# A change to a kernel

A Trainium2 kernel in Tile for eight cores. Each change is traced through the code before it is run; then its result is given, and at the end why.

## The inputs

From the reference program:

~~~python
kernel_name = 'mk_prb_d2_jaxref_r8_f9c1cd'
~~~

The reference program's inputs, by name, type and shape, before any split over the cores:

~~~text
L0_attn_x: bfloat16 [32, 256, 128]
L0_attn_Wq: bfloat16 [128, 128]
L0_attn_bq: bfloat16 [128]
L0_attn_Wdown: bfloat16 [128, 32]
L0_attn_bdown: bfloat16 [32]
L0_attn_Wup: bfloat16 [32, 256]
L0_attn_bup: bfloat16 [256]
L0_attn_Wout: bfloat16 [128, 128]
L0_attn_bout: bfloat16 [128]
L0_ffn_W_gate: bfloat16 [128, 8]
L0_ffn_W_in: bfloat16 [8, 128, 512]
L0_ffn_b_in: bfloat16 [8, 512]
L0_ffn_W_out: bfloat16 [8, 512, 128]
L0_ffn_b_out: bfloat16 [8, 128]
L1_attn_W_in: bfloat16 [128, 384]
L1_attn_b_in: bfloat16 [384]
L1_attn_k0: bfloat16 [1, 128, 128]
L1_attn_k1: bfloat16 [1, 128, 128]
L1_attn_gamma: bfloat16 [128]
L1_attn_beta: bfloat16 [128]
L1_attn_W_out: bfloat16 [128, 128]
L1_attn_b_out: bfloat16 [128]
L1_ffn_gate_w: bfloat16 [8, 128]
L1_ffn_w1: bfloat16 [8, 128, 512]
L1_ffn_b1: bfloat16 [8, 512]
L1_ffn_w2: bfloat16 [8, 512, 128]
L1_ffn_b2: bfloat16 [8, 128]
~~~

## The kernel

This version passes the check below.

~~~python
from contextlib import ExitStack
import ml_dtypes
import numpy as np
import concourse.bass as bass
import concourse.tile as tile
from concourse import mybir
F32 = mybir.dt.float32
BF = mybir.dt.bfloat16
ACT = mybir.ActivationFunctionType
ALU = mybir.AluOpType
AX = mybir.AxisListType
P = 128
NT = 8
NE = 8
EPS = 1e-5
def input_shard_spec():
    return {"L0_attn_x": (("core_a", "core_b", "hbm"), None, None)}
def _dft_tables():
    n = 512
    t = np.arange(256)[:, None].astype(np.float64)
    f = np.arange(256)[None, :].astype(np.float64)
    ang = 2 * np.pi * t * f / n
    alt = (-1.0) ** np.arange(256)
    fa = np.cos(ang)
    fb = -np.sin(ang)
    fb[:, 0] = alt
    fwd = np.concatenate([fa, fb], axis=1)
    ia = 2.0 / n * np.cos(ang)
    ia[:, 0] = 1.0 / n
    ib = -2.0 / n * np.sin(ang)
    ib[:, 0] = alt / n
    inv = np.concatenate([ia, ib], axis=1).T
    fwd2 = fwd.reshape(128, 2, 512)
    fwdk = fwd[:128].reshape(128, 1, 512)
    inv2 = inv.reshape(4, 128, 128, 2).transpose(1, 0, 3, 2)
    return (
        np.concatenate([fwd2.reshape(128, -1), fwdk.reshape(128, -1), inv2.reshape(128, -1)], axis=1)
        .astype(ml_dtypes.bfloat16)
    )
def kernel(tc: tile.TileContext, ins: dict, outs: list) -> None:
    nc = tc.nc
    dft_d = nc.inline_tensor(_dft_tables(), name="dfttab")
    hs_np = np.zeros((P, 16), np.float32)
    hs_np[np.arange(P), np.arange(P) // 8] = 1.0
    cst_d = nc.inline_tensor(np.concatenate([np.eye(P), hs_np], axis=1).astype(ml_dtypes.bfloat16), name="csttab")
    kd = nc.dram_tensor("kd", [2, P, 512], BF)
    with ExitStack() as ctx:
        const = ctx.enter_context(tc.tile_pool(name="const", bufs=1))
        work = ctx.enter_context(tc.tile_pool(name="work", bufs=2))
        big = ctx.enter_context(tc.tile_pool(name="big", bufs=1))
        hpool = ctx.enter_context(tc.tile_pool(name="hp", bufs=3))
        pup = ctx.enter_context(tc.tile_pool(name="pup", bufs=3, space=bass.MemoryType.PSUM))
        pdn = ctx.enter_context(tc.tile_pool(name="pdn", bufs=2, space=bass.MemoryType.PSUM))
        pms = ctx.enter_context(tc.tile_pool(name="pms", bufs=3, space=bass.MemoryType.PSUM))
        x_sb = const.tile([P, NT, P], BF, name="x_sb")
        xr = ins["L0_attn_x"][:, :, :].rearrange("b (p k) d -> p b (k d)", k=2)
        xsv = x_sb[:].rearrange("p (b k) d -> p b (k d)", k=2)
        nc.sync.dma_start(out=xsv[:, 0:2], in_=xr[:, 0:2])
        cst = const.tile([P, P + 16], BF, name="cst")
        nc.scalar.dma_start(out=cst[:], in_=cst_d[:, :])
        identb = cst[:, 0:P]
        hsum = cst[:, P:P + 16]
        wg0 = const.tile([P, NE], BF, name="wg0")
        wq = const.tile([P, P], BF, name="wq")
        wdn = const.tile([P, 32], BF, name="wdn")
        wup = const.tile([32, 256], BF, name="wup")
        wout = const.tile([P, P], BF, name="wout")
        win0 = const.tile([P, NE, 512], BF, tag="w0a", name="win0")
        wou0 = const.tile([P, NE, 4, P], BF, tag="w0b", name="wou0")
        win1 = const.tile([P, NE, 512], BF, name="win1")
        wou1 = const.tile([P, NE, 4, P], BF, name="wou1")
        def load_experts(eng, lo, hi, win, wou, wi_d, wo_d):
            eng.dma_start(out=win[:, lo:hi], in_=wi_d[lo:hi].rearrange("e d m -> d e m"))
            eng.dma_start(
                out=wou[:, lo:hi].rearrange("p e c d -> p e (c d)"),
                in_=wo_d[lo:hi].rearrange("e (p c) d -> p e (c d)", c=4),
            )
        brw = const.tile([16, 512], BF, name="brw")
        NR = 13
        rows = const.tile([NR, P], BF, name="rows")
        nc.vector.memset(rows[:], 0.0)
        nc.scalar.dma_start(out=brw[0:8], in_=ins["L0_ffn_b_in"][:, :])
        load_experts(nc.scalar, 0, 1, win0, wou0, ins["L0_ffn_W_in"], ins["L0_ffn_W_out"])
        nc.sync.dma_start(out=wdn[:], in_=ins["L0_attn_Wdown"][:, :])
        nc.sync.dma_start(out=wup[:], in_=ins["L0_attn_Wup"][:, :])
        nc.sync.dma_start(out=rows[12:13, 0:32], in_=ins["L0_attn_bdown"][None, :])
        nc.sync.dma_start(out=rows[8:9], in_=ins["L0_attn_bq"][None, :])
        nc.sync.dma_start(out=wq[:], in_=ins["L0_attn_Wq"][:, :])
        nc.sync.dma_start(out=wg0[:], in_=ins["L0_ffn_W_gate"][:, :])
        nc.sync.dma_start(out=xsv[:, 2:4], in_=xr[:, 2:4])
        nc.scalar.dma_start(out=brw[8:16], in_=ins["L1_ffn_b1"][:, :])
        nc.scalar.dma_start(out=rows[0:8], in_=ins["L1_ffn_gate_w"][:, :])
        nc.scalar.dma_start(out=rows[10:11], in_=ins["L1_attn_gamma"][None, :])
        nc.scalar.dma_start(out=rows[11:12], in_=ins["L1_attn_beta"][None, :])
        bvr = const.tile([1, 256], BF, name="bvr")
        nc.sync.dma_start(out=bvr[:], in_=ins["L0_attn_bup"][None, :])
        load_experts(nc.sync, 1, 2, win0, wou0, ins["L0_ffn_W_in"], ins["L0_ffn_W_out"])
        for e in (2, 4, 6):
            load_experts(nc.sync, e, e + 2, win0, wou0, ins["L0_ffn_W_in"], ins["L0_ffn_W_out"])
        nc.sync.dma_start(out=wout[:], in_=ins["L0_attn_Wout"][:, :])
        bo0 = const.tile([9, P], BF, name="bo0")
        nc.sync.dma_start(out=bo0[0:8], in_=ins["L0_ffn_b_out"][:, :])
        nc.sync.dma_start(out=bo0[8:9], in_=ins["L0_attn_bout"][None, :])
        def late_loads():
            nc.sync.dma_start(out=bo1[0:8], in_=ins["L1_ffn_b2"][:, :])
            nc.sync.dma_start(out=bo1[8:9], in_=ins["L1_attn_b_out"][None, :])
            nc.sync.dma_start(out=kk[:, 0], in_=ins["L1_attn_k0"][0])
            nc.sync.dma_start(out=kk[:, 1], in_=ins["L1_attn_k1"][0])
            nc.sync.dma_start(out=wi1[:], in_=ins["L1_attn_W_in"][:, :])
            nc.sync.dma_start(out=bi1[:], in_=ins["L1_attn_b_in"][None, :])
            nc.sync.dma_start(out=wo1[:], in_=ins["L1_attn_W_out"][:, :])
            nc.sync.dma_start(out=dft[:], in_=dft_d[:, :])
            for q in range(4):
                load_experts(nc.sync, 2 * q, 2 * q + 2, win1, wou1, ins["L1_ffn_w1"], ins["L1_ffn_w2"])
        bo1 = const.tile([9, P], BF, name="bo1")
        kk = const.tile([P, 2, P], BF, name="kk")
        wi1 = const.tile([P, 384], BF, name="wi1")
        bi1 = const.tile([1, 384], BF, name="bi1")
        wo1 = const.tile([P, P], BF, name="wo1")
        dft = const.tile([P, 2560], BF, name="dft")
        fwd = dft[:, 0:1024].rearrange("p (k f) -> p k f", k=2)
        fwdk = dft[:, 1024:1536]
        inv = dft[:, 1536:2560].rearrange("p (m k t) -> p m k t", m=4, k=2)
        identf = const.tile([P, P], F32, name="identf_s")
        nc.vector.tensor_copy(identf[:], identb)
        ones = const.tile([1, P], BF, name="ones")
        nc.vector.memset(ones[:], 1.0)
        negh = const.tile([P, NT], F32, name="negh")
        nc.gpsimd.memset(negh[:], -0.5)
        def psm(shape, dt=F32):
            return pms.tile(shape, dt, tag="ms", name="ms")
        def rstd(var_ap, n, tag):
            r = work.tile([P, n], F32, tag="rstd" + tag, name="rstd")
            ve = work.tile([P, n], F32, tag="ve" + tag, name="ve")
            nc.vector.tensor_scalar(ve[:], var_ap, EPS, None, ALU.add)
            nc.gpsimd.tensor_tensor(r[:], ve[:], negh[:, 0:n], ALU.pow)
            return r
        def layernorm(src, tag):
            st = work.tile([P, 4, 6], F32, tag="st" + tag, name="st")
            mv = work.tile([P, 4, 2], F32, tag="mv" + tag, name="mv")
            for t in range(4):
                nc.vector.bn_stats(st[:, t], src[:, t])
                nc.vector.bn_aggr(mv[:, t], st[:, t])
            r = rstd(mv[:, :, 1], 4, tag)
            xn = big.tile([P, 4, P], F32, tag="xn" + tag, name="xn", bufs=2)
            for t in range(4):
                nc.vector.tensor_scalar(xn[:, t], src[:, t], mv[:, t, 0:1], r[:, t:t + 1], ALU.subtract, ALU.mult)
            return xn, mv, r
        def transpose_hilo(xn, tag):
            pt = psm([P, 4, P])
            for t in range(4):
                nc.tensor.transpose(pt[:, t], xn[:, t], identf[:])
            hi = big.tile([P, 4 * P], BF, tag="hi" + tag, name="hi", bufs=2)
            lo = big.tile([P, 4 * P], BF, tag="lo" + tag, name="lo", bufs=2)
            nc.scalar.copy(hi[:], pt[:].rearrange("p a b -> p (a b)"))
            nc.vector.tensor_tensor(lo[:], pt[:].rearrange("p a b -> p (a b)"), hi[:], ALU.subtract)
            return hi, lo
        def gate(hi, lo, wg, tag):
            pl = psm([P, 4, NE])
            for t in range(4):
                sl = slice(t * P, (t + 1) * P)
                nc.tensor.matmul(pl[:, t], hi[:, sl], wg, start=True, stop=False)
                nc.tensor.matmul(pl[:, t], lo[:, sl], wg, start=False, stop=True)
            lg = work.tile([P, 4, NE], F32, tag="lg" + tag, name="lg")
            nc.vector.tensor_copy(lg[:], pl[:])
            m8 = work.tile([P, 4, 8], F32, tag="m8" + tag, name="m8")
            for t in range(4):
                nc.vector.max(m8[:, t], lg[:, t])
            df = work.tile([P, 4], F32, tag="df" + tag, name="df")
            nc.vector.tensor_tensor(df[:], m8[:, :, 0], m8[:, :, 1], ALU.subtract)
            th = work.tile([P, 4], F32, tag="th" + tag, name="th")
            nc.scalar.activation(th[:], df[:], ACT.Tanh, scale=0.5)
            w2 = work.tile([P, 4], F32, tag="w2" + tag, name="w2")
            nc.vector.tensor_scalar(w2[:], th[:], -0.5, 0.5, ALU.mult, ALU.add)
            eq = work.tile([P, 4, NE], F32, tag="eq" + tag, name="eq")
            ge = work.tile([P, 4, NE], F32, tag="ge" + tag, name="ge")
            b8 = lambda ap: ap.unsqueeze(2).to_broadcast([P, 4, NE])
            nc.vector.tensor_tensor(eq[:], lg[:], b8(m8[:, :, 0]), ALU.is_equal)
            nc.vector.tensor_tensor(ge[:], lg[:], b8(m8[:, :, 1]), ALU.is_ge)
            nc.vector.tensor_tensor(eq[:], eq[:], b8(th[:]), ALU.mult)
            nc.vector.tensor_tensor(ge[:], ge[:], b8(w2[:]), ALU.mult)
            c = work.tile([P, 4, 9], F32, tag="c" + tag, name="c")
            nc.vector.memset(c[:, :, 8:9], 1.0)
            nc.vector.tensor_tensor(c[:, :, 0:8], eq[:], ge[:], ALU.add)
            pc = psm([9, 4, P])
            for t in range(4):
                nc.tensor.transpose(pc[:, t], c[:, t], identf[:])
            cT = work.tile([9, 4 * P], BF, tag="cT" + tag, name="cT")
            nc.scalar.copy(cT[:], pc[:].rearrange("p a b -> p (a b)"))
            return c, cT
        def moe(hi, c, win, wou, layer, base, last=None, extra=None):
            acc = base
            for e in range(NE):
                h = hpool.tile([P, 4, 512], BF, tag="h", name="h")
                wv = win[:, e].rearrange("d (m c) -> d c m", c=4)
                for ch in range(4):
                    pu = pup.tile([P, 512], F32, tag="up", name="pu")
                    nc.tensor.matmul(pu[:], wv[:, ch], hi[:], start=True, stop=True)
                    nc.scalar.activation(h[:, ch], pu[:], ACT.Gelu, bias=bcol[:, ch, 8 * layer + e:8 * layer + e + 1])
                py = pdn.tile([P, 4, P], F32, tag="dn", name="py")
                for t in range(4):
                    for ch in range(4):
                        nc.tensor.matmul(py[:, t], h[:, ch, t * P:(t + 1) * P], wou[:, e, ch], start=(ch == 0), stop=(ch == 3))
                if last is not None and e == NE - 1:
                    pre = big.tile([P, 4, P], F32, tag="pre", name="pre")
                    nc.vector.tensor_tensor(pre[:], acc[:], extra[:], ALU.add)
                    acc = pre
                    for t in range(4):
                        nc.vector.scalar_tensor_tensor(last[:, t], py[:, t], c[:, t, e:e + 1], acc[:, t], ALU.mult, ALU.add)
                    return None
                z = work.tile([P, 4, P], BF, tag="z", name="z", bufs=3)
                nc.vector.tensor_tensor(z[:], py[:], c[:, :, e:e + 1].to_broadcast([P, 4, P]), ALU.mult)
                nacc = big.tile([P, 4, P], F32, tag="acc", name="acc", bufs=4)
                nc.gpsimd.tensor_tensor(nacc[:], acc if e == 0 else acc[:], z[:], ALU.add)
                acc = nacc
            return acc
        pbc = psm([P, 4, 16], BF)
        bcol = const.tile([P, 4, 16], F32, name="bcol")
        bv4 = brw[:].rearrange("e (m c) -> e c m", c=4)
        for ch in range(4):
            nc.tensor.transpose(pbc[:, ch], bv4[:, ch], identb[0:16, 0:16])
        nc.vector.tensor_copy(bcol[:], pbc[:])
        pr = psm([P, NR], BF)
        nc.tensor.transpose(pr[:, 0:NR], rows[:], identb[0:NR, 0:NR])
        cols = const.tile([P, NR], F32, name="cols")
        nc.vector.tensor_copy(cols[:], pr[:])
        wg1 = const.tile([P, NE], BF, name="wg1")
        nc.vector.tensor_copy(wg1[:], pr[:, 0:8])
        beta_b = const.tile([P, 1], BF, name="beta_b")
        nc.vector.tensor_copy(beta_b[:], pr[:, 11:12])
        kbias = const.tile([P, 1], F32, name="kbias")
        wupk = const.tile([32, P], BF, name="wupk")
        wupv = const.tile([32, P], BF, name="wupv")
        bvp = const.tile([1, P], BF, name="bvp")
        bkp = const.tile([1, P], BF, name="bkp")
        nc.vector.tensor_copy(bkp[:].rearrange("l (d h) -> l d h", d=8), bvr[:].rearrange("l (h two d) -> l two d h", two=2, d=8)[:, 0])
        nc.vector.tensor_copy(wupk[:].rearrange("l (d h) -> l d h", d=8), wup[:].rearrange("l (h two d) -> l two d h", two=2, d=8)[:, 0])
        nc.vector.tensor_copy(wupv[:].rearrange("l (d h) -> l d h", d=8), wup[:].rearrange("l (h two d) -> l two d h", two=2, d=8)[:, 1])
        nc.vector.tensor_copy(bvp[:].rearrange("l (d h) -> l d h", d=8), bvr[:].rearrange("l (h two d) -> l two d h", two=2, d=8)[:, 1])
        pkb = psm([P, 1])
        nc.tensor.matmul(pkb[:], bkp[:], ones[:, 0:1], start=True, stop=True)
        nc.vector.tensor_copy(kbias[:], pkb[:])
        L0 = []
        for hf in range(2):
            xh = x_sb[:, 4 * hf:4 * hf + 4]
            xn, mv, r = layernorm(xh, "a")
            hi, lo = transpose_hilo(xn, "a")
            c, cT = gate(hi, lo, wg0[:], "a")
            pl = psm([32, 512])
            nc.tensor.matmul(pl[:], wdn[:], hi[:], start=True, stop=True)
            latT = work.tile([32, 512], BF, tag="latT", name="latT")
            nc.scalar.activation(latT[:], pl[:], ACT.Identity, bias=cols[0:32, 12:13])
            pk = psm([P, 512])
            nc.tensor.matmul(pk[:], wupk[:], latT[:], start=True, stop=True)
            kT = work.tile([P, 512], BF, tag="kT", name="kT")
            nc.scalar.activation(kT[:], pk[:], ACT.Identity, bias=kbias[:])
            nc.sync.dma_start(out=kd[hf], in_=kT[:])
            ks = []
            for g in range(0, 16, 4):
                kg = big.tile([P, 4, 512], BF, tag="ks", name="ks", bufs=5)
                ks.append(kg)
                base = kd[hf, g:g + 4]
                src = bass.AP(base.tensor, base.offset, [[0, 16], [16 * 512, 8], [1, 4 * 512]])
                nc.sync.dma_start(out=kg[:].rearrange("p g t -> p (g t)"), in_=src)
            pq = psm([P, 512])
            nc.tensor.matmul(pq[:], wq[:], hi[:], start=True, stop=True)
            qT = work.tile([P, 512], BF, tag="qT", name="qT")
            nc.scalar.activation(qT[:], pq[:], ACT.Identity, bias=cols[:, 8:9])
            pv = psm([P, 4, P])
            for t in range(4):
                nc.tensor.matmul(pv[:, t], latT[:, t * P:(t + 1) * P], wupv[:], start=True, stop=False)
                nc.tensor.matmul(pv[:, t], ones[:], bvp[:], start=False, stop=True)
            vt = work.tile([P, 4, P], BF, tag="vt", name="vt")
            nc.scalar.copy(vt[:], pv[:])
            for kg in ks:
                nc.vector.tensor_tensor(kg[:], kg[:], qT[:].unsqueeze(1).to_broadcast([P, 4, 512]), ALU.mult)
            sc = work.tile([P, 4, 16, 16], F32, tag="sc", name="sc", bufs=1)
            for t2 in range(2):
                ps = psm([P, 2, 16, 16])
                for tt in range(2):
                    t = 2 * t2 + tt
                    for g in range(16):
                        nc.tensor.matmul(ps[:, tt, g], ks[g // 4][:, g % 4, t * P:(t + 1) * P], hsum, start=True, stop=True)
                psv = ps[:].rearrange("p t g h -> p t h g")
                mx = work.tile([P, 2, 16], F32, tag="mx", name="mx")
                nc.vector.tensor_reduce(mx[:], psv, AX.X, ALU.max)
                nc.vector.tensor_tensor(sc[:, 2 * t2:2 * t2 + 2], psv, mx[:].unsqueeze(3).to_broadcast([P, 2, 16, 16]), ALU.subtract)
            ex = work.tile([P, 4, 16, 16], BF, tag="ex", name="ex")
            nc.scalar.activation(ex[:], sc[:], ACT.Exp, scale=float(1.0 / np.sqrt(8.0)))
            sm = work.tile([P, 4, 16], F32, tag="sm", name="sm")
            nc.vector.tensor_reduce(sm[:], ex[:], AX.X, ALU.add)
            rc = work.tile([P, 4, 16], F32, tag="rc", name="rc")
            nc.vector.reciprocal(rc[:], sm[:])
            t4 = work.tile([P, 4, P, 4], BF, tag="t4", name="t4", bufs=1)
            for t in range(4):
                pd = big.tile([P, 16, 8, 16], BF, tag="pd", name="pd", bufs=2)
                nc.vector.tensor_tensor(
                    pd[:],
                    ex[:, t].unsqueeze(2).to_broadcast([P, 16, 8, 16]),
                    vt[:, t].rearrange("p (d g) -> p d g", g=16).unsqueeze(1).to_broadcast([P, 16, 8, 16]),
                    ALU.mult,
                )
                pf = pd[:].rearrange("p h d g -> p (h d) g")
                t8 = work.tile([P, P, 8], BF, tag="t8", name="t8")
                nc.vector.tensor_tensor(t8[:], pf[:, :, 0:8], pf[:, :, 8:16], ALU.add)
                nc.vector.tensor_tensor(t4[:, t], t8[:, :, 0:4], t8[:, :, 4:8], ALU.add)
            t4 = t4[:].rearrange("p t c g -> p (t c) g")
            t2_ = work.tile([P, 512, 2], BF, tag="t2", name="t2", bufs=1)
            nc.vector.tensor_tensor(t2_[:], t4[:, :, 0:2], t4[:, :, 2:4], ALU.add)
            t1_ = work.tile([P, 512], F32, tag="t1", name="t1", bufs=1)
            nc.vector.tensor_tensor(t1_[:], t2_[:, :, 0], t2_[:, :, 1], ALU.add)
            ob = work.tile([P, 4, P], BF, tag="ob", name="ob")
            nc.vector.tensor_tensor(
                ob[:].rearrange("p t (h d) -> p (t h) d", d=8),
                t1_[:].rearrange("p (a d) -> p a d", d=8),
                rc[:].rearrange("p t h -> p (t h)").unsqueeze(2).to_broadcast([P, 64, 8]),
                ALU.mult,
            )
            po = psm([P, 4, P], BF)
            for t in range(4):
                nc.tensor.transpose(po[:, t], ob[:, t], identb)
            oT = work.tile([P, 512], BF, tag="oT", name="oT")
            nc.scalar.copy(oT[:], po[:].rearrange("p a b -> p (a b)"))
            pa = psm([P, 4, P])
            for t in range(4):
                sl = slice(t * P, (t + 1) * P)
                nc.tensor.matmul(pa[:, t], cT[:, sl], bo0[:], start=True, stop=False)
                nc.tensor.matmul(pa[:, t], oT[:, sl], wout[:], start=False, stop=True)
            att_o = big.tile([P, 4, P], F32, tag="att_o", name="att_o", bufs=2)
            nc.scalar.copy(att_o[:], pa[:])
            acc = moe(hi, c, win0, wou0, 0, xh)
            x1 = big.tile([P, 4, P], F32, tag="x1", name="x1", bufs=2)
            nc.vector.tensor_tensor(x1[:], att_o[:], acc[:], ALU.add)
            L0.append(x1)
            if hf == 0:
                late_loads()
        wig = const.tile([P, 384], BF, name="wig")
        nc.vector.tensor_scalar(wig[:], wi1[:], cols[:, 10:11], None, ALU.mult)
        pb = psm([1, 384])
        nc.tensor.matmul(pb[:], beta_b[:], wi1[:], start=True, stop=True)
        brow = const.tile([1, 384], BF, name="brow")
        nc.vector.tensor_tensor(brow[:], pb[:], bi1[:], ALU.add)
        pbb = psm([P, 384])
        nc.tensor.matmul(pbb[:], ones[:], brow[:], start=True, stop=True)
        bb = const.tile([P, 384], F32, name="bb")
        nc.scalar.copy(bb[:], pbb[:])
        CT = const.tile([P, 2, 4, 2, P], BF, name="CT")
        for i in range(2):
            pk = psm([P, P], BF)
            nc.tensor.transpose(pk[:], kk[:, i], identb)
            kT_ = work.tile([P, P], BF, tag="kTt", name="kTt")
            nc.scalar.copy(kT_[:], pk[:])
            pf = psm([P, 4, P])
            for m in range(4):
                nc.tensor.matmul(pf[:, m], fwdk[:, m * P:(m + 1) * P], kT_[:], start=True, stop=True)
            nc.scalar.copy(CT[:, i, 0], pf[:, 0:2])
            nc.scalar.copy(CT[:, i, 3], pf[:, 0:2])
            nc.scalar.copy(CT[:, i, 2], pf[:, 2:4])
            nc.vector.tensor_scalar(CT[:, i, 1], pf[:, 2:4], -1.0, None, ALU.mult)
            nc.vector.tensor_copy(CT[0:1, i, 3, 0], pf[0:1, 2])
            nc.vector.memset(CT[0:1, i, 1, 0], 0.0)
            nc.vector.memset(CT[0:1, i, 2, 0], 0.0)
        def conv(src, i):
            ab = work.tile([P, 4, 256], BF, tag="cab", name="cab")
            for m2 in range(2):
                pf = psm([P, 2, 256])
                for mm in range(2):
                    m = 2 * m2 + mm
                    for k in range(2):
                        nc.tensor.matmul(pf[:, mm], fwd[:, k, m * P:(m + 1) * P], src[:, k], start=(k == 0), stop=(k == 1))
                nc.scalar.copy(ab[:, 2 * m2:2 * m2 + 2], pf[:])
            y = work.tile([P, 4, 256], BF, tag="cy", name="cy")
            t1 = work.tile([P, 2, 256], BF, tag="ct1", name="ct1")
            v4 = lambda ap: ap.rearrange("p k (b d) -> p k b d", b=2)
            cb = lambda j: CT[:, i, j].unsqueeze(2).to_broadcast([P, 2, 2, P])
            for o, (ja, jb) in enumerate(((0, 1), (2, 3))):
                yo = y[:, 2 * o:2 * o + 2]
                nc.vector.tensor_tensor(v4(yo), v4(ab[:, 0:2]), cb(ja), ALU.mult)
                nc.vector.tensor_tensor(v4(t1[:]), v4(ab[:, 2:4]), cb(jb), ALU.mult)
                nc.vector.tensor_tensor(yo, yo, t1[:], ALU.add)
            po = psm([P, 2, 256])
            for k in range(2):
                for m in range(4):
                    nc.tensor.matmul(po[:, k], inv[:, m, k], y[:, m], start=(m == 0), stop=(m == 3))
            return po
        every = [const.tile([P, 8, 512], BF, tag="w0" + "ab"[i], name="every%d" % i) for i in range(2)]
        mine = const.tile([P, 2, 4, P], BF, name="mine")
        ov = outs[0][:, :, :].rearrange("(r b) (p k) d -> p r b (k d)", r=8, k=2)
        coll = tc.collective(replica_groups=[list(range(8))], shared_outs=[every[0][:], every[1][:]], sems=2)
        cc = coll.__enter__()
        for hf in range(2):
            x1 = L0[hf]
            xn, mv, r1 = layernorm(x1, "b")
            hi, lo = transpose_hilo(xn, "b")
            c, cT = gate(hi, lo, wg1[:], "b")
            v2 = work.tile([P, 4], F32, tag="v2", name="v2")
            nc.vector.tensor_tensor(v2[:], r1[:], r1[:], ALU.mult)
            nc.vector.tensor_tensor(v2[:], v2[:], mv[:, :, 1], ALU.mult)
            r2 = rstd(v2[:], 4, "b2")
            pj = big.tile([P, 3, 2, 2, P], BF, tag="pj", name="pj")
            for t in range(4):
                pp = psm([P, 384])
                nc.tensor.matmul(pp[:], hi[:, t * P:(t + 1) * P], wig[:], start=True, stop=True)
                nc.vector.scalar_tensor_tensor(pj[:, :, t % 2, t // 2], pp[:].rearrange("p (w d) -> p w d", w=3), r2[:, t:t + 1], bb[:].rearrange("p (w d) -> p w d", w=3), ALU.mult, ALU.add)
            f2 = lambda w: pj[:, w].rearrange("p k b d -> p k (b d)")
            y1 = conv(f2(0), 0)
            z1 = work.tile([P, 2, 256], BF, tag="z1", name="z1")
            nc.vector.tensor_tensor(z1[:], y1[:], f2(1), ALU.mult)
            y2 = conv(z1[:], 1)
            z2 = work.tile([P, 2, 256], BF, tag="z2", name="z2")
            nc.vector.tensor_tensor(z2[:], y2[:], f2(2), ALU.mult)
            pz = psm([P, 4, P], BF)
            for t in range(4):
                nc.tensor.transpose(pz[:, t], z2[:, t % 2, (t // 2) * P:(t // 2 + 1) * P], identb)
            zT = work.tile([P, 512], BF, tag="zT", name="zT")
            nc.scalar.copy(zT[:], pz[:].rearrange("p a b -> p (a b)"))
            pa = psm([P, 4, P])
            for t in range(4):
                sl = slice(t * P, (t + 1) * P)
                nc.tensor.matmul(pa[:, t], cT[:, sl], bo1[:], start=True, stop=False)
                nc.tensor.matmul(pa[:, t], zT[:, sl], wo1[:], start=False, stop=True)
            xs = big.tile([P, 4, P], F32, tag="xs", name="xs")
            nc.gpsimd.tensor_tensor(xs[:], x1[:], xn[:], ALU.add)
            accB = big.tile([P, 4, P], F32, tag="accB", name="accB")
            nc.scalar.copy(accB[:], pa[:])
            moe(hi, c, win1, wou1, 1, xs[:], last=mine[:, hf], extra=accB)
            cc.remote_dma_broadcast_einops(every[hf][:], mine[:, hf].rearrange("p t d -> p (t d)"), remote_sem=cc.sems[hf], repeat="R p f -> S p R f")
            cc.wait_inc(cc.sems[hf], 16, acquire=[every[hf][:]])
            for b in range(2):
                for r2_ in range(2):
                    eng = nc.sync if r2_ else nc.scalar
                    eng.dma_start(out=ov[:, 4 * r2_:4 * r2_ + 4, 2 * hf + b], in_=every[hf][:, 4 * r2_:4 * r2_ + 4].rearrange("p r (b f) -> p r b f", b=2)[:, :, b])
        coll.__exit__(None, None, None)
~~~

## The check

Each version is built for the chip and then run in the instruction-level simulator with its race detector on. The run must end, and the outputs must be finite and agree with the reference within bounds. A version can fail by a data race, a semaphore race, a deadlock, NaN or inf, wrong values, a read of memory that it has not written, or a refusal by the build. The simulator fills memory that was never written with NaN and refuses most reads of bytes that still belong to an earlier tile. Tile gives a tile its slot at its first write; tiles of one tag take their slots in the order in which the code first writes them, while other ready work may be reordered; a deadlock over slots is found when the kernel is built.

## Change 1, to the kernel above

~~~diff
--- before.py
+++ after.py
@@ -81,13 +81,13 @@
         nc.vector.memset(rows[:], 0.0)
         nc.scalar.dma_start(out=brw[0:8], in_=ins["L0_ffn_b_in"][:, :])
         load_experts(nc.scalar, 0, 1, win0, wou0, ins["L0_ffn_W_in"], ins["L0_ffn_W_out"])
+        nc.sync.dma_start(out=xsv[:, 2:4], in_=xr[:, 2:4])
         nc.sync.dma_start(out=wdn[:], in_=ins["L0_attn_Wdown"][:, :])
         nc.sync.dma_start(out=wup[:], in_=ins["L0_attn_Wup"][:, :])
         nc.sync.dma_start(out=rows[12:13, 0:32], in_=ins["L0_attn_bdown"][None, :])
         nc.sync.dma_start(out=rows[8:9], in_=ins["L0_attn_bq"][None, :])
         nc.sync.dma_start(out=wq[:], in_=ins["L0_attn_Wq"][:, :])
         nc.sync.dma_start(out=wg0[:], in_=ins["L0_ffn_W_gate"][:, :])
-        nc.sync.dma_start(out=xsv[:, 2:4], in_=xr[:, 2:4])
         nc.scalar.dma_start(out=brw[8:16], in_=ins["L1_ffn_b1"][:, :])
         nc.scalar.dma_start(out=rows[0:8], in_=ins["L1_ffn_gate_w"][:, :])
         nc.scalar.dma_start(out=rows[10:11], in_=ins["L1_attn_gamma"][None, :])
@@ -188,32 +188,29 @@
             cT = work.tile([9, 4 * P], BF, tag="cT" + tag, name="cT")
             nc.scalar.copy(cT[:], pc[:].rearrange("p a b -> p (a b)"))
             return c, cT
-        def moe(hi, c, win, wou, layer, base, last=None, extra=None):
-            acc = base
-            for e in range(NE):
-                h = hpool.tile([P, 4, 512], BF, tag="h", name="h")
-                wv = win[:, e].rearrange("d (m c) -> d c m", c=4)
+        def expert(st, e, win, wou, layer):
+            hi, c = st["hi"], st["c"]
+            h = hpool.tile([P, 4, 512], BF, tag="h", name="h")
+            wv = win[:, e].rearrange("d (m c) -> d c m", c=4)
+            for ch in range(4):
+                pu = pup.tile([P, 512], F32, tag="up", name="pu")
+                nc.tensor.matmul(pu[:], wv[:, ch], hi[:], start=True, stop=True)
+                nc.scalar.activation(h[:, ch], pu[:], ACT.Gelu, bias=bcol[:, ch, 8 * layer + e:8 * layer + e + 1])
+            py = pdn.tile([P, 4, P], F32, tag="dn", name="py")
+            for t in range(4):
                 for ch in range(4):
-                    pu = pup.tile([P, 512], F32, tag="up", name="pu")
-                    nc.tensor.matmul(pu[:], wv[:, ch], hi[:], start=True, stop=True)
-                    nc.scalar.activation(h[:, ch], pu[:], ACT.Gelu, bias=bcol[:, ch, 8 * layer + e:8 * layer + e + 1])
-                py = pdn.tile([P, 4, P], F32, tag="dn", name="py")
+                    nc.tensor.matmul(py[:, t], h[:, ch, t * P:(t + 1) * P], wou[:, e, ch], start=(ch == 0), stop=(ch == 3))
+            if layer == 1 and e == NE - 1:
+                pre = big.tile([P, 4, P], F32, tag="pre", name="pre")
+                nc.vector.tensor_tensor(pre[:], st["acc"], st["att"][:], ALU.add)
                 for t in range(4):
-                    for ch in range(4):
-                        nc.tensor.matmul(py[:, t], h[:, ch, t * P:(t + 1) * P], wou[:, e, ch], start=(ch == 0), stop=(ch == 3))
-                if last is not None and e == NE - 1:
-                    pre = big.tile([P, 4, P], F32, tag="pre", name="pre")
-                    nc.vector.tensor_tensor(pre[:], acc[:], extra[:], ALU.add)
-                    acc = pre
-                    for t in range(4):
-                        nc.vector.scalar_tensor_tensor(last[:, t], py[:, t], c[:, t, e:e + 1], acc[:, t], ALU.mult, ALU.add)
-                    return None
-                z = work.tile([P, 4, P], BF, tag="z", name="z", bufs=3)
-                nc.vector.tensor_tensor(z[:], py[:], c[:, :, e:e + 1].to_broadcast([P, 4, P]), ALU.mult)
-                nacc = big.tile([P, 4, P], F32, tag="acc", name="acc", bufs=4)
-                nc.gpsimd.tensor_tensor(nacc[:], acc if e == 0 else acc[:], z[:], ALU.add)
-                acc = nacc
-            return acc
+                    nc.vector.scalar_tensor_tensor(st["out"][:, t], py[:, t], c[:, t, e:e + 1], pre[:, t], ALU.mult, ALU.add)
+                return
+            z = work.tile([P, 4, P], BF, tag="z", name="z", bufs=3)
+            nc.vector.tensor_tensor(z[:], py[:], c[:, :, e:e + 1].to_broadcast([P, 4, P]), ALU.mult)
+            nacc = big.tile([P, 4, P], F32, tag="acc", name="acc", bufs=4)
+            nc.gpsimd.tensor_tensor(nacc[:], st["acc"], z[:], ALU.add)
+            st["acc"] = nacc[:]
         pbc = psm([P, 4, 16], BF)
         bcol = const.tile([P, 4, 16], F32, name="bcol")
         bv4 = brw[:].rearrange("e (m c) -> e c m", c=4)
@@ -240,12 +237,18 @@
         pkb = psm([P, 1])
         nc.tensor.matmul(pkb[:], bkp[:], ones[:, 0:1], start=True, stop=True)
         nc.vector.tensor_copy(kbias[:], pkb[:])
-        L0 = []
-        for hf in range(2):
+        S0 = [dict(), dict()]
+        S1 = [dict(), dict()]
+        def ln0(hf):
             xh = x_sb[:, 4 * hf:4 * hf + 4]
             xn, mv, r = layernorm(xh, "a")
             hi, lo = transpose_hilo(xn, "a")
-            c, cT = gate(hi, lo, wg0[:], "a")
+            S0[hf].update(xh=xh, hi=hi, lo=lo, acc=xh)
+        def gate0(hf):
+            st = S0[hf]
+            st["c"], st["cT"] = gate(st["hi"], st["lo"], wg0[:], "a")
+        def proj_k(hf):
+            hi = S0[hf]["hi"]
             pl = psm([32, 512])
             nc.tensor.matmul(pl[:], wdn[:], hi[:], start=True, stop=True)
             latT = work.tile([32, 512], BF, tag="latT", name="latT")
@@ -262,6 +265,9 @@
                 base = kd[hf, g:g + 4]
                 src = bass.AP(base.tensor, base.offset, [[0, 16], [16 * 512, 8], [1, 4 * 512]])
                 nc.sync.dma_start(out=kg[:].rearrange("p g t -> p (g t)"), in_=src)
+            S0[hf].update(ks=ks, latT=latT)
+        def proj_qv(hf):
+            hi, latT = S0[hf]["hi"], S0[hf]["latT"]
             pq = psm([P, 512])
             nc.tensor.matmul(pq[:], wq[:], hi[:], start=True, stop=True)
             qT = work.tile([P, 512], BF, tag="qT", name="qT")
@@ -272,6 +278,9 @@
                 nc.tensor.matmul(pv[:, t], ones[:], bvp[:], start=False, stop=True)
             vt = work.tile([P, 4, P], BF, tag="vt", name="vt")
             nc.scalar.copy(vt[:], pv[:])
+            S0[hf].update(qT=qT, vt=vt)
+        def scores(hf):
+            ks, qT = S0[hf]["ks"], S0[hf]["qT"]
             for kg in ks:
                 nc.vector.tensor_tensor(kg[:], kg[:], qT[:].unsqueeze(1).to_broadcast([P, 4, 512]), ALU.mult)
             sc = work.tile([P, 4, 16, 16], F32, tag="sc", name="sc", bufs=1)
@@ -291,6 +300,9 @@
             nc.vector.tensor_reduce(sm[:], ex[:], AX.X, ALU.add)
             rc = work.tile([P, 4, 16], F32, tag="rc", name="rc")
             nc.vector.reciprocal(rc[:], sm[:])
+            S0[hf].update(ex=ex, rc=rc)
+        def attend(hf):
+            ex, rc, vt, cT = (S0[hf][k] for k in ("ex", "rc", "vt", "cT"))
             t4 = work.tile([P, 4, P, 4], BF, tag="t4", name="t4", bufs=1)
             for t in range(4):
                 pd = big.tile([P, 16, 8, 16], BF, tag="pd", name="pd", bufs=2)
@@ -328,38 +340,44 @@
                 nc.tensor.matmul(pa[:, t], oT[:, sl], wout[:], start=False, stop=True)
             att_o = big.tile([P, 4, P], F32, tag="att_o", name="att_o", bufs=2)
             nc.scalar.copy(att_o[:], pa[:])
-            acc = moe(hi, c, win0, wou0, 0, xh)
+            S0[hf]["att"] = att_o
+        def finish0(hf):
             x1 = big.tile([P, 4, P], F32, tag="x1", name="x1", bufs=2)
-            nc.vector.tensor_tensor(x1[:], att_o[:], acc[:], ALU.add)
-            L0.append(x1)
-            if hf == 0:
-                late_loads()
+            nc.vector.tensor_tensor(x1[:], S0[hf]["att"][:], S0[hf]["acc"], ALU.add)
+            S1[hf]["x1"] = x1
+        def moe0(hf, lo, hi):
+            for e in range(lo, hi):
+                expert(S0[hf], e, win0, wou0, 0)
+        def moe1(hf, lo, hi):
+            for e in range(lo, hi):
+                expert(S1[hf], e, win1, wou1, 1)
         wig = const.tile([P, 384], BF, name="wig")
-        nc.vector.tensor_scalar(wig[:], wi1[:], cols[:, 10:11], None, ALU.mult)
-        pb = psm([1, 384])
-        nc.tensor.matmul(pb[:], beta_b[:], wi1[:], start=True, stop=True)
         brow = const.tile([1, 384], BF, name="brow")
-        nc.vector.tensor_tensor(brow[:], pb[:], bi1[:], ALU.add)
-        pbb = psm([P, 384])
-        nc.tensor.matmul(pbb[:], ones[:], brow[:], start=True, stop=True)
         bb = const.tile([P, 384], F32, name="bb")
-        nc.scalar.copy(bb[:], pbb[:])
         CT = const.tile([P, 2, 4, 2, P], BF, name="CT")
-        for i in range(2):
-            pk = psm([P, P], BF)
-            nc.tensor.transpose(pk[:], kk[:, i], identb)
-            kT_ = work.tile([P, P], BF, tag="kTt", name="kTt")
-            nc.scalar.copy(kT_[:], pk[:])
-            pf = psm([P, 4, P])
-            for m in range(4):
-                nc.tensor.matmul(pf[:, m], fwdk[:, m * P:(m + 1) * P], kT_[:], start=True, stop=True)
-            nc.scalar.copy(CT[:, i, 0], pf[:, 0:2])
-            nc.scalar.copy(CT[:, i, 3], pf[:, 0:2])
-            nc.scalar.copy(CT[:, i, 2], pf[:, 2:4])
-            nc.vector.tensor_scalar(CT[:, i, 1], pf[:, 2:4], -1.0, None, ALU.mult)
-            nc.vector.tensor_copy(CT[0:1, i, 3, 0], pf[0:1, 2])
-            nc.vector.memset(CT[0:1, i, 1, 0], 0.0)
-            nc.vector.memset(CT[0:1, i, 2, 0], 0.0)
+        def setup1():
+            nc.vector.tensor_scalar(wig[:], wi1[:], cols[:, 10:11], None, ALU.mult)
+            pb = psm([1, 384])
+            nc.tensor.matmul(pb[:], beta_b[:], wi1[:], start=True, stop=True)
+            nc.vector.tensor_tensor(brow[:], pb[:], bi1[:], ALU.add)
+            pbb = psm([P, 384])
+            nc.tensor.matmul(pbb[:], ones[:], brow[:], start=True, stop=True)
+            nc.scalar.copy(bb[:], pbb[:])
+            for i in range(2):
+                pk = psm([P, P], BF)
+                nc.tensor.transpose(pk[:], kk[:, i], identb)
+                kT_ = work.tile([P, P], BF, tag="kTt", name="kTt")
+                nc.scalar.copy(kT_[:], pk[:])
+                pf = psm([P, 4, P])
+                for m in range(4):
+                    nc.tensor.matmul(pf[:, m], fwdk[:, m * P:(m + 1) * P], kT_[:], start=True, stop=True)
+                nc.scalar.copy(CT[:, i, 0], pf[:, 0:2])
+                nc.scalar.copy(CT[:, i, 3], pf[:, 0:2])
+                nc.scalar.copy(CT[:, i, 2], pf[:, 2:4])
+                nc.vector.tensor_scalar(CT[:, i, 1], pf[:, 2:4], -1.0, None, ALU.mult)
+                nc.vector.tensor_copy(CT[0:1, i, 3, 0], pf[0:1, 2])
+                nc.vector.memset(CT[0:1, i, 1, 0], 0.0)
+                nc.vector.memset(CT[0:1, i, 2, 0], 0.0)
         def conv(src, i):
             ab = work.tile([P, 4, 256], BF, tag="cab", name="cab")
             for m2 in range(2):
@@ -386,26 +404,41 @@
         every = [const.tile([P, 8, 512], BF, tag="w0" + "ab"[i], name="every%d" % i) for i in range(2)]
         mine = const.tile([P, 2, 4, P], BF, name="mine")
         ov = outs[0][:, :, :].rearrange("(r b) (p k) d -> p r b (k d)", r=8, k=2)
+        S1[0]["out"], S1[1]["out"] = mine[:, 0], mine[:, 1]
         coll = tc.collective(replica_groups=[list(range(8))], shared_outs=[every[0][:], every[1][:]], sems=2)
         cc = coll.__enter__()
-        for hf in range(2):
-            x1 = L0[hf]
+        def ln1(hf):
+            x1 = S1[hf]["x1"]
             xn, mv, r1 = layernorm(x1, "b")
             hi, lo = transpose_hilo(xn, "b")
-            c, cT = gate(hi, lo, wg1[:], "b")
+            S1[hf].update(hi=hi, lo=lo, mv=mv, r1=r1)
+            xs = big.tile([P, 4, P], F32, tag="xs", name="xs", bufs=2)
+            nc.gpsimd.tensor_tensor(xs[:], x1[:], xn[:], ALU.add)
+            S1[hf]["acc"] = xs[:]
+        def gate1(hf):
+            st = S1[hf]
+            st["c"], st["cT"] = gate(st["hi"], st["lo"], wg1[:], "b")
+        def proj1(hf):
+            hi, mv, r1 = (S1[hf][k] for k in ("hi", "mv", "r1"))
             v2 = work.tile([P, 4], F32, tag="v2", name="v2")
             nc.vector.tensor_tensor(v2[:], r1[:], r1[:], ALU.mult)
             nc.vector.tensor_tensor(v2[:], v2[:], mv[:, :, 1], ALU.mult)
             r2 = rstd(v2[:], 4, "b2")
-            pj = big.tile([P, 3, 2, 2, P], BF, tag="pj", name="pj")
+            pj = big.tile([P, 3, 2, 2, P], BF, tag="pj", name="pj", bufs=2)
             for t in range(4):
                 pp = psm([P, 384])
                 nc.tensor.matmul(pp[:], hi[:, t * P:(t + 1) * P], wig[:], start=True, stop=True)
                 nc.vector.scalar_tensor_tensor(pj[:, :, t % 2, t // 2], pp[:].rearrange("p (w d) -> p w d", w=3), r2[:, t:t + 1], bb[:].rearrange("p (w d) -> p w d", w=3), ALU.mult, ALU.add)
+            S1[hf]["pj"] = pj
+        def conv1(hf):
+            pj = S1[hf]["pj"]
             f2 = lambda w: pj[:, w].rearrange("p k b d -> p k (b d)")
             y1 = conv(f2(0), 0)
             z1 = work.tile([P, 2, 256], BF, tag="z1", name="z1")
             nc.vector.tensor_tensor(z1[:], y1[:], f2(1), ALU.mult)
+            S1[hf].update(z1=z1, f2=f2)
+        def conv2(hf):
+            z1, f2, cT = (S1[hf][k] for k in ("z1", "f2", "cT"))
             y2 = conv(z1[:], 1)
             z2 = work.tile([P, 2, 256], BF, tag="z2", name="z2")
             nc.vector.tensor_tensor(z2[:], y2[:], f2(2), ALU.mult)
@@ -419,15 +452,55 @@
                 sl = slice(t * P, (t + 1) * P)
                 nc.tensor.matmul(pa[:, t], cT[:, sl], bo1[:], start=True, stop=False)
                 nc.tensor.matmul(pa[:, t], zT[:, sl], wo1[:], start=False, stop=True)
-            xs = big.tile([P, 4, P], F32, tag="xs", name="xs")
-            nc.gpsimd.tensor_tensor(xs[:], x1[:], xn[:], ALU.add)
-            accB = big.tile([P, 4, P], F32, tag="accB", name="accB")
+            accB = big.tile([P, 4, P], F32, tag="accB", name="accB", bufs=2)
             nc.scalar.copy(accB[:], pa[:])
-            moe(hi, c, win1, wou1, 1, xs[:], last=mine[:, hf], extra=accB)
+            S1[hf]["att"] = accB
+        def emit(hf):
             cc.remote_dma_broadcast_einops(every[hf][:], mine[:, hf].rearrange("p t d -> p (t d)"), remote_sem=cc.sems[hf], repeat="R p f -> S p R f")
             cc.wait_inc(cc.sems[hf], 16, acquire=[every[hf][:]])
             for b in range(2):
                 for r2_ in range(2):
                     eng = nc.sync if r2_ else nc.scalar
                     eng.dma_start(out=ov[:, 4 * r2_:4 * r2_ + 4, 2 * hf + b], in_=every[hf][:, 4 * r2_:4 * r2_ + 4].rearrange("p r (b f) -> p r b f", b=2)[:, :, b])
+        ln0(0)
+        proj_k(0)
+        gate0(0)
+        moe0(0, 0, 1)
+        proj_qv(0)
+        ln0(1)
+        proj_k(1)
+        moe0(0, 1, 3)
+        gate0(1)
+        proj_qv(1)
+        moe0(0, 3, 4)
+        late_loads()
+        scores(0)
+        moe0(0, 4, 8)
+        attend(0)
+        moe0(1, 0, 3)
+        finish0(0)
+        scores(1)
+        setup1()
+        ln1(0)
+        gate1(0)
+        moe0(1, 3, 6)
+        attend(1)
+        proj1(0)
+        moe0(1, 6, 8)
+        finish0(1)
+        moe1(0, 0, 3)
+        ln1(1)
+        gate1(1)
+        conv1(0)
+        moe1(0, 3, 6)
+        proj1(1)
+        conv2(0)
+        moe1(0, 6, 8)
+        emit(0)
+        moe1(1, 0, 2)
+        conv1(1)
+        moe1(1, 2, 4)
+        conv2(1)
+        moe1(1, 4, 8)
+        emit(1)
         coll.__exit__(None, None, None)
~~~

### Trace

1. Hunks in order.
 - (a) The `xsv[:, 2:4]` load moves ahead of the `wdn` load on `nc.sync`.
 - (b) `moe` becomes `expert(st, e, ...)`, one expert per call, with state in dicts. Tags `h`, `up`, `dn`, `z`, `acc`, `pre` are kept.
 - (c) The layer-0 body is split into `ln0`, `gate0`, `proj_k`, `proj_qv`, `scores`, `attend`, `finish0`.
 - (d) Layer-1 setup becomes `setup1()`, with its const tiles still made outside.
 - (e) `every`, `mine` and `coll.__enter__()` now stand before any layer-0 compute in code order.
 - (f) The layer-1 body is split into `ln1`, `gate1`, `proj1`, `conv1`, `conv2`, `emit`; `xs`, `pj`, `accB` get `bufs=2`.
 - (g) A new call list interleaves the halves; `late_loads()` moves ahead of `scores(0)`.

2. Hunk a. `x_sb` columns for batches 2 and 3 are written by one DMA, before `ln0(1)` reads `x_sb[:, 4:8]`. The destination is disjoint from its neighbours' destinations, so only the issue order changes.

3. Hunk b, names and types. `S0[hf]["acc"]` starts as `xh`, an AP; after expert 0 it is `nacc[:]`, also an AP. `S1[hf]["acc"]` starts as `xs[:]`. The last layer-1 expert reads `st["att"][:]` (`accB`) and writes `st["out"][:, t]`, where `out` is `mine[:, hf]`, set before the calls. `conv2(0)` sets `att` before `moe1(0, 6, 8)`, and `conv2(1)` before `moe1(1, 4, 8)`. The sum keeps its order: base, z0..z6, `accB`, then expert 7. GpSimd still sees only SBUF operands.

4. Does the `acc` tag (4 slots) jam when the halves overlap? The first writes are A0..A7 for half 0, then B0..B2 before `finish0(0)` reads A7. A7 stays live while B0, B1, B2 rotate: at B1, the live tiles are A7, B0 and B1, so three slots. `finish0(0)` needs `att_o`, and `attend(0)` comes before B0 in code. B7 is held until `finish0(1)`, before layer 1 starts its own chain. In layer 1 half 0 makes seven `acc` tiles and finishes before `moe1(1, 0, 2)`. Four slots suffice.

5. Tag `ks` has 5 slots and each half takes 4. `proj_k(1)` precedes `scores(0)`, so tiles 0..3 belong to half 0, tile 4 is half 1's first, and tile 5 needs tile 0's slot. Tile 0's last reader is the matmul `ks[g // 4][:, g % 4, ...]` at t=3, written later in code. Is that a cycle?
 `scores(0)` needs `ks` of half 0, `qT`, `hsum`, a `sc` slot, and `ms` slots in code order. The `ms` tiles in between belong to `proj_k(1)` (`pl`, `pk`), experts none, `gate0(1)` (`pl`, `pc`) and `proj_qv(1)` (`pq`, `pv`). `pk` is released by the `kT` activation, and none of these reads `kg` of half 1.
 `scores(0)` reads nothing loaded by `late_loads`, and the layer-0 weights were issued earlier. The edge points backward but no path returns, so tiles 5..7 simply arrive late.

6. Other tags written twice before the first is read out: `hia`, `loa`, `ca`, `cTa`, `latT`, `kT`, `qT`, `vt`, `ex`, `rc`, `att_o`, `x1`, `hib`, `cb`, `cTb`. Each has two tiles in all and two slots. `mvb` and `rstdb` are held from `ln1` to `proj1`, with two slots for two halves. `pj(0)` is read in `conv2(0)`, after `proj1(1)` writes `pj(1)`; this is covered by the new `bufs=2`. `xs(0)` is written and read before `xs(1)` can matter, and there are two slots anyway. `sc`, `t4`, `t2`, `t1`, `pre` at one slot are produced and consumed within one call. Closed by counts.

7. PSUM: 3 + 2 + 3 tiles of one bank each, eight banks, unchanged. Every `ms` tile is consumed inside the function that makes it; `conv` returns `po`, read by the very next `tensor_tensor`. No more than three live tiles are ever required.

8. First-read checks. `late_loads()` writes `wi1`, `bi1`, `kk`, `dft`, `bo1`, `wo1` and `win1`/`wou1` before `setup1()` and `moe1`. `wig`, `bb` and `CT` are written in `setup1()`, ahead of `proj1(0)` and `conv1(0)`. `S1[hf]["x1"]` is set by `finish0(hf)` before `ln1(hf)`. `cT` is set by `gate0(0)` before `attend(0)`, and by `gate1(0)` before `conv2(0)`. No name is read before it is set.

9. SBUF growth is `xs` 2048 + `accB` 2048 + `pj` 3072 = 7168 B per partition. Totals in bytes:
 - const: 57408 (the four expert tables 32768, `dft` 5120, `CT` 4096, `x_sb` 2048, `mine` 2048, `bb` 1536, the rest 9792).
 - work: gates 7168, norms 896, `z` 3072, `latT`/`kT`/`qT`/`vt` 8192, `sc` 4096, `mx` 256, `ex` 4096, `sm`/`rc` 1024, `t4` 4096, `t8` 4096, `t2`/`t1` 4096, `ob`/`oT` 4096, `kTt` 512, conv 10240, `v2` 64, `z1`/`z2`/`zT` 6144; sum 62144.
 - big: `xn` 8192, `hi`/`lo` 8192, `pre` 2048, `acc` 8192, `ks` 20480, `pd` 8192, `att_o` 4096, `x1` 4096, `pj` 6144, `xs` 4096, `accB` 4096; sum 77824.
 - hp: 12288.

 The total is 209664. The Trainium skill's SBUF page gives 224 KiB less 16 KiB of descriptor scratch, about 212992. About 3.3 KiB remains, so it fits narrowly.

10. Hunk e. `every[0]` and `every[1]` share one-slot tags `w0a`, `w0b` with `win0`, `wou0`. `coll.__enter__()` with `shared_outs` now precedes `moe0` in code. Could a peer overwrite `win0` before `moe0(1, 6, 8)` reads it? `win0` is first written by the loads, so it holds the slot; its release depends on all its accessors, including those written later. Any claim of `every` at entry therefore waits for the last `wv[...]` matmul of layer 0.
 Does that wait loop back? Layer 0 reads nothing from the collective, so the claim can be scheduled after it. The printed lines do not show what `__enter__` emits; if it emits something that holds an engine in code order, a hang would follow. Ordinary compute stood inside the scope before, but layer-0 work did not. This remains the open risk.

11. `emit(0)` sends `mine[:, 0]`, written by expert 7 of half 0, then waits for 16 on `cc.sems[0]`; half 1 uses `cc.sems[1]`. No core's send for half 0 depends on its half-1 work. The scalar-queue output DMAs may stall later Gelus until peers send, but every peer can reach its send. No cross-core cycle.

12. Weighing: names, slot counts, bytes and arithmetic close. The riskiest new access is the claim of `every` written ahead of the readers of `win0`, closed by the slot rule on `tag="w0" + "ab"[i]` and the release over all accessors; the hidden content of `__enter__` leaves deadlock as the runner-up. The forecast is that the version should pass.

Verdict before the run: it passes the check (chance of passing: 72 in 100).

### Result

The version passed the check.

## Why change 1 passed

A near version deadlocked:

~~~text
concourse.bass_interp.DeadlockException: Deadlock detected!
Tile pj_1662 (needed by I-1665, InstTensorScalarPtr from kernel.py::431) is waiting for a slot of tag 'pj' (without tag= or offset=, a tile's tag is its name) of pool 'big' (bufs=1); all of that tag's slots are held by pj_1268.
Tile ms_1672 (needed by I-1673, InstMatmult from kernel.py::430) is waiting for a slot of tag 'ms' (without tag= or offset=, a tile's tag is its name) of pool 'pms' (bufs=3); all of that tag's slots are held by ms_1663, ms_1666, ms_1669.
If the tiles on a line above must be live at the same time, raise bufs= for their tag or give some of them another tag.
[cut]
~~~

From that version to this one:

~~~diff
--- before.py
+++ after.py
@@ -425,5 +425,5 @@
             nc.vector.tensor_tensor(v2[:], v2[:], mv[:, :, 1], ALU.mult)
             r2 = rstd(v2[:], 4, "b2")
-            pj = big.tile([P, 3, 2, 2, P], BF, tag="pj", name="pj")
+            pj = big.tile([P, 3, 2, 2, P], BF, tag="pj", name="pj", bufs=2)
             for t in range(4):
                 pp = psm([P, 384])
~~~

The easiest place to break is `pj`. The call list puts `proj1(1)` before `conv2(0)`. `conv1(0)` has by then read `f2(0)` and `f2(1)`, but `f2(2)` of half 0 is read only inside `conv2(0)`. In code order two `pj` tiles are therefore live together, and `bufs=2` on `pj` provides for that.

The near version differs only in lacking that `bufs=2`, so the pool's `bufs=1` applied. Its message says `pj_1662` waits on `pj_1268`, likely half 1's tile waiting on half 0's. The three `ms` holders, `ms_1663`, `ms_1666` and `ms_1669`, are likely the first three `pp` tiles. Each is freed by the `scalar_tensor_tensor` that writes the blocked `pj`. `ms_1672`, likely the fourth `pp`, finds no slot. `conv2(0)` would free the old `pj`, but its own `psm` tiles stand later in code, and tiles of one tag are first written in code order. That closes the cycle.

The slot shortage comes from the message; the first-write order is the stated Tile rule. In the kernel before the change, one slot sufficed because all of half 0's layer-1 work stood before half 1's. Tile found the near version's deadlock at build, so no program resulted. The passing version on a chip: not run.

The trace in hindsight. The forecast was right. Step 6 decided it: `pj(0)` is read in `conv2(0)` after `proj1(1)` writes, "covered by the new `bufs=2`". It did not follow the `ms` cycle, and step 12 ranked another risk first. Step 6's heading "written twice before the first is read out" is false for `loa`, `latT`, `kT`, `ex`, `rc`, `att_o` and `x1`: in code order half 0's tile is read out before half 1's is written. Two slots cover them either way.

Step 11 is false in "No core's send for half 0 depends on its half-1 work". `mine[:, 0]` is computed from half 0's layer-1 `acc` tiles, and tiles of one tag are first written in code order, so those come after half 1's eight layer-0 `acc` tiles. That dependence is local, so no cross-core cycle follows.

Step 9 recounts to 209664 of about 212,800 bytes, leaving about 3,100. Step 10 rested on unprinted `__enter__` code; the pass settles that doubt for build and simulator only.

To carry over. When the stages of two halves are interleaved, check each tile that a later stage of the first half still reads after the second half's first write of the same tag: its slots must cover both if that late reader waits on work behind the blocked write; where no path returns, as with `ks` in step 5, the second half's tiles simply arrive late. Check also whether that late reader needs PSUM tiles queued, by first-write order, behind the blocked producer's tiles.
